# A change to a kernel

A Trainium2 kernel in raw Bass. Each change is traced through the code before it is run; then its result is given, and at the end why.

## The inputs

From the reference program:

~~~python
kernel_name = 'mk_seq_postln_d1_jaxref_r4_9dc92a'
_drawn_inputs = setup_inputs
def setup_inputs(seed: int=0):
    np.random.seed(seed)
    _w = jnp.asarray
    def _L0_attn_setup():
        import jax, jax.numpy as jnp
        import numpy as np
        D_MODEL = 256
        D_STATE = 64
        EXPAND = 2
        D_INNER = D_MODEL * EXPAND
        DT_RANK = 32
        B, L = (4, 1024)
        key = jax.random.key(seed)
        ks = jax.random.split(key, 8)
        s = lambda fan_in: 1.0 / np.sqrt(fan_in)
        return {'x': jax.random.normal(ks[0], (B, L, D_MODEL), dtype=jnp.float32), 'W_in': jax.random.uniform(ks[1], (2 * D_INNER, D_MODEL), minval=-s(D_MODEL), maxval=s(D_MODEL)), 'conv_w': jax.random.uniform(ks[2], (D_INNER, 1, 4), minval=-s(4), maxval=s(4)), 'conv_b': jax.random.uniform(ks[3], (D_INNER,), minval=-s(4), maxval=s(4)), 'W_x': jax.random.uniform(ks[4], (DT_RANK + 2 * D_STATE, D_INNER), minval=-s(D_INNER), maxval=s(D_INNER)), 'W_dt': jax.random.uniform(ks[5], (D_INNER, DT_RANK), minval=-s(DT_RANK), maxval=s(DT_RANK)), 'b_dt': jax.random.uniform(ks[6], (D_INNER,), minval=-s(DT_RANK), maxval=s(DT_RANK)), 'W_out': jax.random.uniform(ks[7], (D_MODEL, D_INNER), minval=-s(D_INNER), maxval=s(D_INNER))}
    _L0_attn_in = _L0_attn_setup()
    def _L0_ffn_setup():
        import jax, jax.numpy as jnp
        import numpy as np
        E = 16
        K = 4
        NG = 4
        TG = 2
        SCALE = 2.5
        NORM_TOPK = True
        H = 256
        I = 128
        SH_I = I * 2
        B, S = (2, 512)
        key = jax.random.key(seed)
        ks = jax.random.split(key, 9)
        def w(k, shape, fan_in):
            return jax.random.normal(k, shape, jnp.float32) * (1.0 / np.sqrt(fan_in))
        return {'hidden_states': jax.random.normal(ks[0], (B, S, H), jnp.float32), 'gate_w': w(ks[1], (E, H), H), 'gate_bias': jnp.zeros((E,), jnp.float32), 'Wg': w(ks[2], (E, I, H), H), 'Wu': w(ks[3], (E, I, H), H), 'Wd': w(ks[4], (E, H, I), I), 'Ws_g': w(ks[5], (SH_I, H), H), 'Ws_u': w(ks[6], (SH_I, H), H), 'Ws_d': w(ks[7], (H, SH_I), SH_I)}
    _L0_ffn_in = _L0_ffn_setup()
    _d = {'L0_attn_x': _L0_attn_in['x'], 'L0_attn_W_in': _L0_attn_in['W_in'], 'L0_attn_conv_w': _L0_attn_in['conv_w'], 'L0_attn_conv_b': _L0_attn_in['conv_b'], 'L0_attn_W_x': _L0_attn_in['W_x'], 'L0_attn_W_dt': _L0_attn_in['W_dt'], 'L0_attn_b_dt': _L0_attn_in['b_dt'], 'L0_attn_W_out': _L0_attn_in['W_out'], 'L0_ffn_gate_w': _L0_ffn_in['gate_w'], 'L0_ffn_gate_bias': _L0_ffn_in['gate_bias'], 'L0_ffn_Wg': _L0_ffn_in['Wg'], 'L0_ffn_Wu': _L0_ffn_in['Wu'], 'L0_ffn_Wd': _L0_ffn_in['Wd'], 'L0_ffn_Ws_g': _L0_ffn_in['Ws_g'], 'L0_ffn_Ws_u': _L0_ffn_in['Ws_u'], 'L0_ffn_Ws_d': _L0_ffn_in['Ws_d']}
    _x0 = _d['L0_attn_x']
    _d['L0_attn_x'] = jax.random.normal(jax.random.fold_in(jax.random.key(seed), 1), (2, 2048, 256), dtype=_x0.dtype)
    del _x0
    return _d
def setup_inputs(seed=0):
    import zlib
    import numpy as np
    out = dict(_drawn_inputs(seed))
    spreads = {'L0_ffn_gate_bias': (0.0, 0.1)}
    factors = {'L0_attn_W_x': 6.592, 'L0_attn_W_dt': 6.322, 'L0_attn_b_dt': 5.03}
    for name, (base, spread) in spreads.items():
        noise = np.random.default_rng([zlib.crc32(name.encode()), seed]).standard_normal(out[name].shape)
        drawn = base * np.exp(spread * noise) if base else spread * noise
        out[name] = jnp.asarray(drawn.astype(out[name].dtype))
    for name, factor in factors.items():
        out[name] = (out[name] * factor).astype(out[name].dtype)
    return out
~~~

## The kernel

This version passes the check below. Parts that the changes do not touch are left out, as marked.

~~~python
import concourse.bass as bass
from concourse import mybir
from contextlib import ExitStack
P = 128
F32 = mybir.dt.float32
F32R = mybir.dt.float32r
BF16 = mybir.dt.bfloat16
I32 = mybir.dt.int32
ALU = mybir.AluOpType
ACT = mybir.ActivationFunctionType
AX_X = mybir.AxisListType.X
EPS = 1e-5
# ... lines 13 to 18 left out
def mamba_moe(nc, x_tok, x_T, w_in_T, conv_w, conv_b, w_x_T, w_dt_T, b_dt, w_out_T,
# ... lines 20 to 22 left out
    R = w_dt_T.shape[0]
    TAPS = conv_w.shape[2]
    E, _, I = wg_T.shape
# ... lines 26 to 28 left out
    SUB = T // P
    KD, KI, KS = D // P, DI // P, SH // P
    NG = 4
    EG = E // NG
    ROW = D + 2 * E
# ... lines 34 to 40 left out
    LISTED = (EARLY, NTILES - EARLY)
    CUTS = (2, 3)
# ... lines 43 to 49 left out
    with ExitStack() as ctx:
# ... lines 51 to 54 left out
        psum = ctx.enter_context(nc.psum_tensor("psum", [P, 8, T], F32))
        res = sb("res", [P, N // P, D])
        ident = sb("ident", [P, P])
# ... lines 58 to 71 left out
        row = [sb(f"row{i}", [P, SUB, ROW]) for i in range(2)]
        row_id = [sb(f"row_id{i}", [P, SUB, TOP], I32) for i in range(2)]
        NSEG = CLASSES * E
        row_flat = [row[i][:, :, :].rearrange("p b r -> p (b r)") for i in range(2)]
# ... lines 76 to 124 left out
        before = p1sb("before", [P, NG, NG])
# ... lines 126 to 148 left out
        row.append(p1sb("row2", [P, SUB, ROW]))
        row_id.append(p1sb("row_id2", [P, SUB, TOP], I32))
        wout = p1sb("wout", [P, KI, D])
        ROWS = len(row)
# ... lines 153 to 180 left out
        wsgu_f = sh[:, :, :]
        wdt_f = sg[0:KDT, 0, :]
        names = """w_in_x0_in w_in_x1_in w_in_z0_in w_in_z1_in w_x_in w_dt_in w_out_in gate_in w_sgu_in w_sd_in consts_in bias_in
            win_h win_l wdt_h wdt_l wdt_step gw_h gw_l wsgu_h wsgu_l
            ones_ready keep_one keep_ready pre_zero pool_set id_ready tri_ready before_ready const_ready
            xT_in xtok_in x_hi_done x_lo_done x_mm z_mm x_evac z_evac halo_in halo_step halo_done conv_step halo_added
            xc_done m_done
            wx_mm dt_hi dt_lo dt_ones wdt_mm abs_done exp_done ln_done sp_done y_done
            wout_mm ln_in bn bn_mv norm_step norm_ready x1_done xt_mm x1T_h x1T_l
            logit_mm logit_out gate_mm gate_sum gate_exp route_step place_step sel_done rank_mm routed sent0 sent1 sent2
            sgu_mm ssilu h_done sd_mm res_done
            raw_in0 raw_in1 table_step table_mm table_done pad_at_done pad_ready pads_out w_high w_low w_stored gu_hi_in d_hi_in
            tile_in0 tile_in1 tile_in2 tile_in3 t_mm t_h t_l gu_mm g_silu e_mul at_mm a_h a_l y_mm
            y_evac y_id_done y_sent0_0 y_sent1_0 y_sent2_0 y_sent3_0 y_sent4_0 y_sent5_0 y_sent0_1 y_sent1_1 y_sent2_1 y_sent3_1
            y_in0 y_in1 y_in2 y_in3 y_in4 y_in5 y_in6 y_in7 y_in8 y_in9 y_in10 y_in11
            pair_in0 pair_in1 pair_step pair_added pair_used0 pair_used1 y_paired y_total
            cut_done
            token_no_ready pick_step picked o_bn o_agg o_norm o_ready o_done o_done_dve stored""".split()
        s = {n: sem(n) for n in names}
        def at_least_alone(eng, name, n):
            if isinstance(n, int):
                return at_least(eng, name, n)
            n = eng.to_reg(n)
            eng.wait_ge(s["ones_ready"], 1)
            eng.wait_ge(s[name], n)
        def at_least(eng, name, n):
            if isinstance(n, int) and n <= 0:
                return
            eng.wait_ge(s[name], n)
        TABLE_STEPS = (17, 29)
        def table_bank(h, i):
            at = (3 * SUB + 1) * E + i * LISTED[h]
            return psum[0:1, (2, 3)[h], at:at + LISTED[h]]
        NQ = NTILES // SUB
        MOST_TILES = (N * TOP + E * (P - 1)) // P
        def tiles_of(q):
            return min(SUB, MOST_TILES - SUB * q)
        assert 0 < tiles_of(NQ - 1)
        def quad(j, u):
            return RING * j + u, u % RING, j + u // RING, u % 2
        def table_values(eng, table, q, most):
            return nc.values_load_multi_w_load_instructions(
                table[0:1, bass.ds(SUB * q, SUB)], engines=(eng.engine,), min_val=0, max_val=most,
                skip_runtime_bounds_check_because="the table is clamped to these bounds")[1]
        def quads_done(tokens):
            return min(-(-(-(-(tokens * TOP + E * (P - 1)) // P)) // SUB), NQ)
        def is_first(j, u):
            return isinstance(j, int) and j == 0 and u == 0
        EQS = EARLY // SUB
        HQ = quads_done((HT - 1) * T)
        NB = NTILES // SUB // RING
        HG = HT + 1
        assert EQS < HQ and NT - HG >= 2
        def half_of(j, u):
            return int((j if isinstance(j, int) else j.min_val) * RING + u >= HQ)
        def each_quad(iteration):
            for q in range(NQ):
                iteration(0, q)
        BESIDE = SUB * HG
        HALF_QUADS = (22, 23, 25, 26, 28, 29, 31, 32, 34, 35)
        SUM_QUADS = (22, 24, 25, 27, 28, 30, 31, 33, 34, 35)
        PAIRS_LOADED = (24, 25, 27, 28, 30, 31, 33, 34)
# ... lines 243 to 249 stand in the diff
        assert [len(v) for v in PICKED.values()] == [2, 1]
        FIRST_NORM, EARLY_NORMED = 29, 8
        NORMS = ((0, EARLY_NORMED), (EARLY_NORMED, BESIDE), (BESIDE, SUB * (NT - 1)), (SUB * (NT - 1), SUB * NT))
        SLOTS = (0, EARLY_NORMED, 0, SUB * (NT - 1) - BESIDE)
        NORM_FIRST = {NQ - 2: (3, 4), NQ - 1: (4, 7)}
        NORM_BEHIND = {NQ - 5: (0, 1), NQ - 4: (1, 2), NQ - 3: (2, 3), NQ - 1: (7, 8)}
        assert all(a + n[1] - n[0] <= NORMED for a, n in zip(SLOTS, NORMS))
        assert 2 * sum(q < FIRST_NORM for q in SUM_QUADS[1:]) >= EARLY_NORMED
        ACT_NORMED = SUB * NT - 2
        STORED = ((0, 8), (8, 14), (14, 20), (20, 24), (24, 28))
        STORES = len(STORED) + 2
        RINGS = (len(EARLY_OUT), len(LATE_OUT))
        def out_slot(q):
            return q % RINGS[0] if q < HQ else (q - HQ) % RINGS[1]
        def out_buffer(q):
            return (EARLY_OUT if q < HQ else LATE_OUT)[out_slot(q)]
        def y_left(eng, q):
            if q < 0:
                return
            h = half_of(0, q)
            at_least(eng, f"y_sent{out_slot(q)}_{h}", 16 * SUB * ((q - HQ * h) // RINGS[h] + 1))
        def out_free(eng, q):
            if q < HQ:
                y_left(eng, q - RINGS[0])
            elif q < HQ + 2:
                at_least(eng, "table_done", 4)
                at_least(eng, f"sent{q - HQ}", 16 * SUB * TOP * len(range(q - HQ, NT, ROWS)))
            elif q < HQ + RINGS[1]:
                for early in range(HQ - RINGS[0], HQ):
                    if EARLY_OUT[out_slot(early)] is LATE_OUT[out_slot(q)]:
                        y_left(eng, early)
            else:
                y_left(eng, q - RINGS[1])
        def results_sent(eng, h, end):
            for b in range(RINGS[h]):
                at_least(eng, f"y_sent{b}_{h}", 16 * SUB * len(range(HQ * h + b, min(end, SENT), RINGS[h])))
        def pick_of(q, n):
            at = tiles_in[:, q - SENT, :, :].rearrange("p b r -> p (b r)")
            return at[:, n * SUB * P:(n + 1) * SUB * P].rearrange("p (b t) -> p b t", t=P)
        def late_slot(b):
            return b - SUB * HG
        def sum_of(g, i):
            return psum[:, SUM_BANKS[g - HG][i // 2], (i % 2) * D:(i % 2 + 1) * D]
        GU_COLS, D_COLS = KD * 2 * I, D
        GU_PIECES, PIECES = E * GU_COLS // WCOLS, (E * GU_COLS + E * D_COLS) // WCOLS
        def piece(i, gu, d):
            if i < GU_PIECES:
                n = WCOLS // GU_COLS
                return gu[:, i * n:(i + 1) * n, :, :].rearrange("p e k i -> p (e k i)")
            n, i = WCOLS // D_COLS, i - GU_PIECES
            return d[:, i * n:(i + 1) * n, :].rearrange("p e d -> p (e d)")
        RAW_FIRST = E // 2
        PIECES_OF = [(0, 1, 2), (3, 4, 5), (6, 7), (8, 9), (10,), (11,)] + [()] * (NT - 6)
        AHEAD = [2 if t < 2 else 1 for t in range(NT)]
        assert sum(map(len, PIECES_OF)) == PIECES
        UP = slice(0, 2)
        def x_turned(q, k):
            return psum[:, 2 if k == 0 else 1 if q == 0 else 5, :]
        TABLE_TILE = HT + 2
        GU_FREE, D_FREE = (5, 13), 8
        LATE_RANKS, LATE_SIZES, LATE_TABLE = 0, 3, 5
        SETTLED = 5
# ... lines 312 to 316 left out
        DT_BANK = 2
# ... lines 318 to 332 left out
        def _(sp_):
# ... lines 334 to 338 left out
            def load_tok(t):
                at_least(sp_, "x1_done", SUB * t)
# ... lines 341 to 352 left out
            with nc.allow_non_contiguous_dma(reason="one row of 512 biases, once"):
# ... lines 354 to 384 left out
            def rows_sent(tiles):
                for i in range(ROWS):
                    at_least(sp_, f"sent{i}", 16 * SUB * TOP * len(range(i, tiles, ROWS)))
# ... lines 388 to 420 left out
            def load_weights_down():
                at_least(sp_, "wout_mm", 2 * NT)
                at_least(sp_, "sent2", 16 * SUB * TOP * len(range(2, NT, ROWS)))
# ... lines 424 to 456 left out
            def load_late(blocks):
                for b in blocks:
# ... lines 459 to 471 left out
            for first, end in zip((0, *CUTS), (*CUTS, SUB)):
                results_sent(sp_, 1, quads_done((NT - 1) * T + end * P))
                load_late(LAST_BLOCKS[first:end])
            for b in LAST_BLOCKS[0:2]:
# ... lines 476 to 483 left out
        def _(pool):
            nc.gpsimd.memset(ident[:, :], 0.0).then_inc(s["pool_set"], 1)
            pool.wait_ge(s["pool_set"], 1)
            nc.gpsimd.affine_select(out=ident[:, :], in_=ident[:, :], compare_op=ALU.not_equal, fill=1.0,
# ... lines 488 to 530 left out
            def send(t, blocks=range(SUB)):
                at_least_alone(pool, "routed", t + 1)
                at_least_alone(pool, "x1_done", SUB * (t + 1))
                for b in blocks:
                    for k in range(TOP):
                        nc.gpsimd.indirect_dma_start(
                            out=x_buf, out_offset=bass.IndirectOffsetOnAxis(ap=row_id[t % ROWS][:, b, k:k + 1], axis=0),
                            in_=row[t % ROWS][:, b, :], in_offset=None).then_inc(s[f"sent{t % ROWS}"], 16)
# ... lines 539 to 583 left out
                at_least_alone(pool, "y_evac", q + 1)
                at_least_alone(pool, "y_id_done", 2 * (SUB * q + tiles_of(q)))
                for i in range(tiles_of(q)):
                    nc.gpsimd.indirect_dma_start(
                        out=y_buf, out_offset=bass.IndirectOffsetOnAxis(ap=y_ids[:, q % IDS, i:i + 1], axis=0),
                        in_=y_sent[:, i, :], in_offset=None, bounds_check=TOP * N - 1, oob_is_err=False) \
                      .then_inc(s[f"y_sent{out_slot(q)}_{half_of(j, u)}"], 16)
            at_least(pool, "wout_mm", 2 * NT)
            nc.gpsimd.iota(token_no[:, :], pattern=[[1, P]], base=LAST_BLOCKS[-1] * P, channel_multiplier=0,
                           allow_small_or_imprecise_dtypes=True).then_inc(s["token_no_ready"], 1)
            each_quad(send_results)
        def split_mm(pe, o, w_hi, w_lo, v_hi, v_lo, start, stop):
            pe.matmul(o, w_hi, v_hi, start=start, stop=False)
            pe.matmul(o, w_hi, v_lo, start=False, stop=False)
            return pe.matmul(o, w_lo, v_hi, start=False, stop=stop)
        @block.tensor
        def _(pe):
            def project(o, t, j):
                for k in range(KD):
                    mm = split_mm(pe, o, win_hi[:, k, j * P:(j + 1) * P], win_lo[:, k, j * P:(j + 1) * P],
                                  x_hi[:, k, :], x_lo[:, k, :], k == 0, k == KD - 1)
                return mm
            def x_proj(t, c):
                if c == 0:
                    at_least(pe, "x_lo_done", t + 1)
                at_least(pe, "conv_step", HALO * (KI * t + c - 1))
                project(psum[:, x_bank(c), :], t, c).then_inc(s["x_mm"], 1)
            def z_proj(t, c):
                if c == 0:
                    at_least(pe, "dt_lo", t)
                elif c == 1:
                    at_least(pe, "gate_sum", t - 1)
                    at_least(pe, "routed", t - 2)
                else:
                    at_least(pe, "z_evac", KI * t + c - 1)
                project(psum[:, z_bank(c), :], t, KI + c).then_inc(s["z_mm"], 1)
            def dt_in(t):
                at_least(pe, "z_evac", KI * t + KI - 1)
                for c in range(KI):
                    at_least(pe, "xc_done", KI * t + c + 1)
                    mm = pe.matmul(psum[0:3 * R, DT_BANK, :], wx[:, c, :], xc[:, c, :],
                                   start=c == 0, stop=c == KI - 1)
                mm.then_inc(s["wx_mm"], 1)
            def dt_out(t, chunks):
                at_least(pe, "dt_lo", t + 1)
                at_least(pe, "x1T_l", KD * t)
                for c in chunks:
                    if c == 2 and 0 < t < NT - 1:
                        at_least(pe, "sp_done", PAIRS * t + 1)
                    elif c == 2 and t > 0:
                        at_least(pe, "conv_step", HALO * KI * NT)
                        at_least(pe, "halo_in", KI * NT)
                    pe.matmul(psum[:, dt_bank(t, c), :], wdt[:, c * P:(c + 1) * P], dt[:, :],
                              start=True, stop=True).then_inc(s["wdt_mm"], 1)
            def out_proj_by_pairs(t):
                if 0 < t < NT - 1:
                    at_least(pe, "sp_done", PAIRS * (t + 1))
                for i in range(PAIRS):
                    at_least(pe, "y_done", PAIRS * t + i + 1)
                    for b in range(SUB):
                        o = psum[:, 4 + b // 2, (b % 2) * D:(b % 2 + 1) * D]
                        for c in (2 * i, 2 * i + 1):
                            mm = pe.matmul(o, m[:, c, b * P:(b + 1) * P], wout[:, c, :], start=c == 0 and b % 2 == 0,
# ... lines 647 to 657 stand in the diff
                at_least(pe, "x1_done", SUB * (t + 1))
                for k in range(KD):
                    for b in range(SUB):
                        mm = pe.transpose(psum[:, 4 + k, b * P:(b + 1) * P], row[t % ROWS][:, b, k * P:(k + 1) * P], ident[:, :])
                    mm.then_inc(s["xt_mm"], 1)
            def gate(t):
                if t == 0:
                    pe.wait_ge(s["gw_h"], 1)
                    pe.wait_ge(s["gw_l"], 1)
                at_least(pe, "x1T_l", KD * (t + 1))
                at_least(pe, "z_evac", KI * min(t + 2, NT))
                if t == NT - 1:
                    at_least(pe, "routed", t)
                o = psum[0:2 * E, 3, :]
                for k in range(KD):
                    pe.matmul(o, gw_split[:, k, :], x1T_hi[:, k, :], start=k == 0, stop=False)
                    mm = pe.matmul(o, gw_split[:, k, :], x1T_lo[:, k, :], start=False, stop=k == KD - 1)
                mm.then_inc(s["logit_mm"], 1)
            def gate_turn(t):
                at_least(pe, "logit_out", t + 1)
                for b in range(SUB):
                    mm = pe.transpose(psum[:, 3, b * 2 * E:(b + 1) * 2 * E], logits[:, b * P:(b + 1) * P],
                                      ident[0:2 * E, 0:2 * E])
                mm.then_inc(s["gate_mm"], 1)
            def shared_up(t, i):
                at_least(pe, "res_done", 2 * t)
                at_least(pe, "h_done", KS * t + i)
                for j in range(2):
                    c = slice(j * SH + i * P, j * SH + (i + 1) * P)
                    for k in range(KD):
                        mm = split_mm(pe, psum[:, 6 + j, :], wsgu_hi[:, k, c], wsgu_lo[:, k, c],
                                      x1T_hi[:, k, :], x1T_lo[:, k, :], k == 0, k == KD - 1)
                mm.then_inc(s["sgu_mm"], 1)
            def ranks(t, logits_read):
                at_least(pe, "sel_done", t + 1)
                at_least(pe, "routed", t)
                at_least(pe, "gate_sum", logits_read)
                first, end = 2 * SUB * E, (3 * SUB + 1) * E
                pe.matmul(psum[:, 3, first:end], tri[:, :], sel_5[:, :, :].rearrange("p b e -> p (b e)"),
                          start=True, stop=False)
                for b in range(SUB):
                    mm = pe.matmul(psum[:, 3, first + (b + 1) * E:end].rearrange("p (b e) -> p b e", e=E), ones[:, :],
                                   sel[:, b:b + 1, :].to_broadcast([P, SUB - b, E]), start=False, stop=b == SUB - 1)
                if t == NT - 1:
                    at = end
                    for b in range(CUTS[-1]):
                        n = sum(cut > b for cut in CUTS)
                        mm = pe.matmul(psum[:, 3, at + (len(CUTS) - n) * E:at + len(CUTS) * E]
                                       .rearrange("p (b e) -> p b e", e=E), ones[:, :],
                                       sel[:, b:b + 1, :].to_broadcast([P, n, E]), start=b == 0, stop=b == CUTS[-1] - 1)
                mm.then_inc(s["rank_mm"], 1)
            def shared_down(t, blocks=range(SUB)):
                at_least(pe, "h_done", KS * (t + 1))
                for b in blocks:
                    o = psum[:, 6 + b // 2, (b % 2) * D:(b % 2 + 1) * D]
                    for c in range(KS):
                        mm = pe.matmul(o, sh[:, c, b * P:(b + 1) * P], wsd[:, c, :], start=c == 0, stop=c == KS - 1)
                    if b % 2:
                        mm.then_inc(s["sd_mm"], 1)
            def table_mm(h):
                at_least(pe, "table_step", sum(TABLE_STEPS[:h + 1]))
                if h == 0:
                    at_least(pe, "dt_lo", NT)
                for i, v in enumerate((tile_ef, tile_row)):
                    mm = pe.matmul(table_bank(h, i), v[:, :], ident[:, 0:LISTED[h]], start=True, stop=True)
                mm.then_inc(s["table_mm"], 1)
            def first_tile():
                x_proj(1, 0)
                dt_out(0, range(0, 2))
                x_proj(1, 1)
                dt_out(0, range(2, KI))
                z_proj(1, 0)
                z_proj(1, 1)
                x_proj(1, 2)
                x_proj(1, 3)
                at_least(pe, "sp_done", 1)
                spin(11, 4)
                pe.wait_ge(s["w_out_in"], 16)
                out_proj_by_pairs(0)
# ... lines 737 to 743 stand in the diff
                x_proj(t + 1, 0)
                dt_out(t, range(0, 2))
                if t > 1:
                    shared_down(t - 2, range(2, SUB))
                gate_turn(t - 1)
                x_proj(t + 1, 1)
                z_proj(t + 1, 0)
                dt_out(t, range(2, KI))
                shared_up(t - 1, 0)
                if t > 1:
                    ranks(t - 2, t)
                x_proj(t + 1, 2)
                out_proj_by_pairs(t)
                z_proj(t + 1, 1)
                shared_up(t - 1, 1)
                x_proj(t + 1, 3)
                z_proj(t + 1, 2)
                z_proj(t + 1, 3)
                shared_down(t - 1, range(0, 2))
                transposes(t)
                dt_in(t + 1)
                gate(t)
            def spin(n, bank=SPARE_BANK):
                for _ in range(n):
                    pe.matmul(psum[:, bank, 0:P], ident[:, :], ident[:, :], start=True, stop=True)
            pe.wait_ge(s["id_ready"], 1)
            at_least(pe, "x_hi_done", 1)
            spin(5)
            pe.wait_ge(s["win_h"], 1)
            pe.wait_ge(s["win_l"], 1)
            for c in range(2):
                x_proj(0, c)
            pe.wait_ge(s["win_h"], 2)
            pe.wait_ge(s["win_l"], 2)
            for c in range(2):
                z_proj(0, c)
            pe.wait_ge(s["win_h"], 3)
            pe.wait_ge(s["win_l"], 3)
            x_proj(0, 2)
            pe.wait_ge(s["win_h"], 4)
            pe.wait_ge(s["win_l"], 4)
            z_proj(0, 2)
            x_proj(0, 3)
            z_proj(0, 3)
            spin(7)
            pe.wait_ge(s["w_x_in"], 48)
            dt_in(0)
            pe.wait_ge(s["wdt_h"], 1)
            pe.wait_ge(s["wdt_l"], 1)
            pe.wait_ge(s["dt_ones"], 1)
            first_tile()
            pe.wait_ge(s["tri_ready"], 1)
            pe.wait_ge(s["ones_ready"], 1)
            pe.wait_ge(s["wsgu_h"], 1)
            pe.wait_ge(s["wsgu_l"], 1)
            pe.wait_ge(s["w_sd_in"], 16)
            for t in range(1, NT - 1):
                tile(t)
            def tile_experts(q):
                return table_values(pe, tile_e, q, E - 1)
            def turn_x(j, u, ks=range(KD)):
                q, slot, turn, par = quad(j, u)
                at_least(pe, f"tile_in{slot}", 16 * (SUB * turn + tiles_of(q)))
                for k in ks:
# ... lines 808 to 811 left out
                    for i in range(tiles_of(q)):
                        mm = pe.transpose(x_turned(q, k)[:, i * P:(i + 1) * P],
                                          tiles_in[:, slot, i, k * P:(k + 1) * P], ident[:, :])
                    mm.then_inc(s["t_mm"], 1)
            def gate_up(j, u, experts):
                q, slot, turn, par = quad(j, u)
                if is_first(j, u):
                    at_least(pe, "gu_hi_in", 48)
                    at_least(pe, "w_low", PIECES)
                at_least(pe, "t_l", KD * (q + 1))
                at_least(pe, "e_mul", q)
                for i, e in enumerate(experts[:tiles_of(q)]):
                    o = psum[:, UP.start + i // 2, (i % 2) * 2 * I:(i % 2 + 1) * 2 * I]
                    r = slice(i * P, (i + 1) * P)
                    for k in range(KD):
                        w_hi, w_lo = (w[:, bass.ds(e, 1), k, :].squeeze(1) for w in (ew_gu_hi, ew_gu_lo))
                        pe.matmul(o, t_hi[par][:, k, r], w_hi, start=k == 0, stop=False)
                        pe.matmul(o, t_hi[par][:, k, r], w_lo, start=False, stop=False)
                        mm = pe.matmul(o, t_lo[par][:, k, r], w_hi, start=False, stop=k == KD - 1)
                mm.then_inc(s["gu_mm"], 1)
            def turn_act(j, u):
                q, slot, turn, par = quad(j, u)
                at_least(pe, "e_mul", q + 1)
                at_least(pe, "a_l", q)
                for i in range(tiles_of(q)):
                    mm = pe.transpose(psum[:, 4, i * P:(i + 1) * P], e_act[:, i, :], ident[:, :])
                mm.then_inc(s["at_mm"], 1)
            def down(j, u, experts):
                q, slot, turn, par = quad(j, u)
                if is_first(j, u):
                    at_least(pe, "d_hi_in", 32)
                    at_least(pe, "res_done", 2 * NT)
                at_least(pe, "a_l", q + 1)
                at_least(pe, "y_evac", q)
                for i, e in enumerate(experts[:tiles_of(q)]):
                    o = psum[:, 6 + i // 2, (i % 2) * D:(i % 2 + 1) * D]
                    r = slice(i * P, (i + 1) * P)
                    w_hi, w_lo = (w[:, bass.ds(e, 1), :].squeeze(1) for w in (ew_d_hi, ew_d_lo))
                    pe.matmul(o, a_hi[:, r], w_hi, start=True, stop=False)
                    pe.matmul(o, a_hi[:, r], w_lo, start=False, stop=False)
                    mm = pe.matmul(o, a_lo[:, r], w_hi, start=False, stop=True)
                mm.then_inc(s["y_mm"], 1)
            def residuals(blocks):
                for b in blocks:
                    pe.matmul(sum_of(b // SUB, b % SUB), ident[:, :], res[:, b, :], start=b % 2 == 0, stop=False)
            def iteration(j, u):
                q = u
                if q + 2 < NQ:
                    turn_x(j, u + 2)
                if q == 1:
                    shared_down(NT - 1)
                    turn_act(j, u)
                if q >= 1:
                    down(j, u - 1, tile_experts(q - 1))
                experts = tile_experts(q + 1) if q + 1 < NQ else None
                if q == NQ - 1:
                    residuals(MOST_BLOCKS[0:2])
                if q != 1:
                    turn_act(j, u)
                if q == 0:
                    shared_up(NT - 1, 1)
                if q + 1 < NQ:
                    gate_up(j, u + 1, experts)
                if q == LATE_TABLE:
                    table_mm(1)
                if q == LATE_RANKS:
                    ranks(NT - 1, NT)
            t = NT - 1
            shared_down(t - 2, range(2, 3))
            dt_out(t, range(0, 2))
            shared_down(t - 2, range(3, SUB))
            gate_turn(t - 1)
            dt_out(t, range(2, KI))
            table_mm(0)
            shared_up(t - 1, 0)
            ranks(t - 2, t)
            out_proj_by_pairs(t)
# ... lines 889 to 904 stand in the diff
                for n, b in enumerate(PICKED[q]):
                    at_least(pe, "picked", 2 * (q - SENT) + n + 1)
                    for i in range(tiles_of(q)):
                        pe.matmul(sum_of(b // SUB, b % SUB), pick_of(q, n)[:, i, :], out_buffer(q)[:, i, :],
                                  start=q == SENT and n == 0 and i == 0, stop=False)
            def late_sums(blocks):
                for b in blocks:
                    u = late_slot(b)
                    if b in UNPAIRED:
                        at_least(pe, f"y_in{u}", 16)
                    else:
                        at_least(pe, "y_paired", PAIRED.index(b) + 1)
                    rows = TOP if b in UNPAIRED else TOP // 2
                    for k in range(rows):
                        mm = pe.matmul(sum_of(b // SUB, b % SUB), ident[:, :], y_in[u][:, k, :], start=False,
                                       stop=b % 2 == 1 and k == rows - 1)
                    mm.then_inc(s["y_total"], 1)
            residuals(MOST_BLOCKS[2:8])
            down(0, NQ - 1, tile_experts(NQ - 1))
            picked_sums(SENT)
            picked_sums(SENT + 1)
            late_sums(MOST_BLOCKS[0:4])
            residuals(LAST_BLOCKS[0:2])
            for b in LAST_BLOCKS[2:4]:
                pe.matmul(sum_of(b // SUB, b % SUB), ident[:, :], res[:, b, :], start=False, stop=False)
            late_sums(MOST_BLOCKS[4:8])
            late_sums(LAST_BLOCKS)
        @block.scalar
        def _(act):
            A = nc.scalar.activation
            def split_x(t):
                at_least(act, "xT_in", 16 * (t + 1))
                at_least(act, "x_mm", KI * t)
                at_least(act, "z_mm", KI * t)
                A(x_hi[:, :, :], xT[:, :, :], ACT.Copy).then_inc(s["x_hi_done"], 1)
            def conv_in(t, chunks):
                for c in chunks:
                    at_least(act, "x_mm", KI * t + c + 1)
                    at_least(act, "halo_done", t + 1)
                    at_least(act, "m_done", KI * (t - 1) + c + 1)
                    at_least(act, "wx_mm", t)
                    A(xc[:, c, :], psum[:, x_bank(c), :], ACT.Identity, bias=cbias[:, c:c + 1],
                      scale=taps[:, c, HALO:HALO + 1]).then_inc(s["x_evac"], 1)
                    A(halo_x[:, c, :], psum[:, x_bank(c), T - HALO:T], ACT.Copy).then_inc(s["halo_in"], 1)
            def silu_z(t, chunks):
                for c in chunks:
                    at_least(act, "z_mm", KI * t + c + 1)
                    at_least(act, "m_done", KI * (t - 1) + c + 1)
                    A(zs[:, c, :], psum[:, z_bank(c), :], ACT.Silu).then_inc(s["z_evac"], 1)
            def silu_xc(t, chunks):
                for c in chunks:
                    at_least(act, "halo_added", PAIRS * t + c // 2 + 1)
                    A(xc[:, c, :], xc[:, c, :], ACT.Silu).then_inc(s["xc_done"], 1)
            def dt_high(t):
                at_least(act, "wx_mm", t + 1)
                at_least(act, "wdt_mm", KI * t)
                A(dt[0:3 * R, :], psum[0:3 * R, DT_BANK, :], ACT.Copy).then_inc(s["dt_hi"], 1)
            def abs_part(t, chunks):
                for c in chunks:
                    at_least(act, "wdt_mm", KI * t + c + 1)
                    at_least(act, "y_done", PAIRS * t)
                    A(sp[:, c, :], psum[:, dt_bank(t, c), :], ACT.Abs).then_inc(s["abs_done"], 1)
# ... lines 967 to 973 left out
            def normalize(t):
                at_least(act, "norm_ready", t + 1)
                at_least(act, f"sent{t % ROWS}", 16 * SUB * TOP * (t // ROWS))
                at_least(act, "res_done", 2 * (t - ROWS + 1))
                for b in range(SUB):
                    A(row[t % ROWS][:, b, 0:D], xtok[:, b, :], ACT.Identity, bias=shift[:, b:b + 1],
                      scale=rstd[:, b:b + 1]).then_inc(s["x1_done"], 1)
# ... lines 981 to 1177 left out
        def _(dve):
# ... lines 1179 to 1283 left out
            def norm_var(t):
                at_least(dve, "x1_done", SUB * t)
# ... lines 1286 to 1306 left out
            def residual_half(t, h):
                at_least(dve, "x1_done", SUB * (t + 1))
                at_least(dve, "sd_mm", 2 * t + h + 1)
                V.scalar_tensor_tensor(res[:, bass.ds(t * SUB + 2 * h, 2), :], row[t % ROWS][:, 2 * h:2 * h + 2, 0:D], 2.0,
# ... lines 1311 to 1432 left out
            def weights_to_rows(t):
                at_least(dve, f"sent{t % ROWS}", 16 * SUB * TOP * (t // ROWS))
                seen("route_step")
                mark(V.scalar_tensor_tensor(row[t % ROWS][:, :, D:D + E], wsel[:, :, :], SCALE,
                                            nabove[:, :].unsqueeze(2).to_broadcast([P, SUB, E]),
                                            ALU.mult, ALU.mult), "route_step")
            def slots_to_rows(t):
                at_least(dve, f"sent{t % ROWS}", 16 * SUB * TOP * (t // ROWS))
                seen("route_step")
                mark(V.scalar_tensor_tensor(row[t % ROWS][:, :, D + E:ROW], slots[:, :, :], float(TOP * T * t),
# ... lines 1443 to 1472 left out
            def place_ids(t):
                seen("place_step")
                V.tensor_scalar(row_id[t % ROWS][:, :, :], pos8[:, :, 0:TOP], 1.0, None, ALU.subtract).then_inc(s["routed"], 1)
# ... lines 1476 to 1513 left out
            def second_sizes():
                V.tensor_copy(pad_at[:, :], counts[0:1, NT, :]).then_inc(s["pad_at_done"], 1)
                at_least(dve, "table_mm", 1)
                at_least(dve, "sent0", 16 * SUB * TOP * len(range(0, NT, ROWS)))
# ... lines 1518 to 1710 left out
            V.tensor_scalar(wdt[bias, :], f32(wdt[bias, :]), ident[bias, 3 * R:3 * R + 1], None, ALU.mult) \
             .then_inc(s["wdt_step"], 1)
            dve.wait_ge(s["wdt_step"], 2)
            V.scalar_tensor_tensor(wdt[bias, :], wdt_f[bias, :], ident[bias, 3 * R + 1:3 * R + 2], f32(wdt[bias, :]),
# ... lines 1715 to 1764 left out
            def aggregate(blocks):
                for b in blocks:
# ... lines 1767 to 1910 left out
            group_cap(r)
            for b in range(SUB):
                norm_mean(t, b)
            pick_kept(r)
            norm_var(t)
            pick_top(r)
            root_bits(var[:, :], half_bits[:, :], "norm_step")
            choose_compare(r)
            root_guess(rstd[:, :], half_bits[:, :], "norm_step")
            choose_place(r)
            root_z(var[:, :], **root)
            choose_above(r)
            root_h(**root_of)
            choose_order(r)
            root_once(**root_of)
            shared_act(r, 1)
            root_h(**root_of)
            choose_ties(r)
            root_series(root_z_[:, :], root_h_[:, :], "norm_step")
            choose_sel(r)
            root_series_end(root_z_[:, :], root_h_[:, :], "norm_step")
            weigh_chosen(r)
            root_last(**root)
            slot_chosen(r)
            norm_shift(t)
            weight_sum(r)
            at_least(dve, "w_stored", 16 * PIECES)
            for k in range(KD):
                turned_low(0, 0, k)
            weight_guard(r)
            slots_to_rows(r)
            weight_norm(r)
            weights_to_rows(r)
            residual(r)
            x1T_low(t)
            place(r)
            turned_low(0, 1, 0)
            shared_act(t, 0)
            turned_low(0, 1, 1)
            gate_logits(t)
            route(t)
            each_quad(iteration)
            for i in range(len(SUM_QUADS), BLOCK_PAIRS):
                first_two(i)
                third(i)
                sum_pair(i)
            def pair(b):
                u = late_slot(b)
                at_least(dve, f"y_in{u}", 16)
                V.tensor_tensor(y_in[u][:, 0:2, :], y_in[u][:, 0:2, :], y_in[u][:, 2:4, :], ALU.add) \
                 .then_inc(s["y_paired"], 1)
            def total_stats(b):
                at_least(dve, "y_total", b - SUB * HG + 2 - b % 2)
                V.bn_stats(o_stats[:, stat_slot(b), :], sum_of(b // SUB, b % SUB)).then_inc(s["o_bn"], 1)
            for b in MOST_BLOCKS[0:4]:
                pair(b)
            aggregate(range(BESIDE - 2, BESIDE))
            norm_begin(1)
            norm_middle(1)
            norm_end(1)
            for b in MOST_BLOCKS[4:8]:
                if b in PAIRED:
                    pair(b)
            for b in MOST_BLOCKS[0:4]:
                total_stats(b)
            for b in LAST_BLOCKS:
                pair(b)
            for b in MOST_BLOCKS[4:8]:
                total_stats(b)
            aggregate(MOST_BLOCKS)
            norm_begin(2)
            norm_middle(2)
            norm_end(2)
            for b in LAST_BLOCKS:
                total_stats(b)
            aggregate(LAST_BLOCKS)
            norm_begin(3)
            norm_middle(3)
            norm_end(3)
            dve.wait_ge(s["o_ready"], len(NORMS))
            first, end = NORMS[-1]
            for b in range(ACT_NORMED, end):
                i = b - first
                V.tensor_scalar(res[:, b, :], sum_of(b // SUB, b % SUB),
                                o_rstd[(len(NORMS) - 1) % 2][:, i:i + 1], o_shift[(len(NORMS) - 1) % 2][:, i:i + 1],
                                ALU.mult, ALU.add).then_inc(s["o_done_dve"], 1)
_ORDER = ("x_tok x_T w_in_T conv_w conv_b w_x_T w_dt_T b_dt w_out_T gate_w_T gate_bias "
          "wg_T wu_T wd_T ws_g_T ws_u_T ws_d_T").split()
def kernel(L0_attn_x, L0_attn_W_in, L0_attn_conv_w, L0_attn_conv_b, L0_attn_W_x, L0_attn_W_dt, L0_attn_b_dt,
           L0_attn_W_out, L0_ffn_gate_w, L0_ffn_gate_bias, L0_ffn_Wg, L0_ffn_Wu, L0_ffn_Wd, L0_ffn_Ws_g,
           L0_ffn_Ws_u, L0_ffn_Ws_d):
    import numpy as np
    import concourse.bacc as bacc
    from concourse import mybir as mb
    from concourse.bass_utils import run_bass_kernel_spmd
    x = np.asarray(L0_attn_x)
    batch, seq, d = x.shape
    x = x.reshape(batch * seq, d)
    per_channel = lambda v: np.asarray(v).reshape(-1, 128).T
    laid = {
        "x_tok": x, "x_T": x.T,
        "w_in_T": np.asarray(L0_attn_W_in).T,
        "conv_w": np.asarray(L0_attn_conv_w).reshape(-1, 128, 4).transpose(1, 0, 2),
        "conv_b": per_channel(L0_attn_conv_b),
        "w_x_T": np.asarray(L0_attn_W_x).T,
        "w_dt_T": np.asarray(L0_attn_W_dt).T,
        "b_dt": per_channel(L0_attn_b_dt),
        "w_out_T": np.asarray(L0_attn_W_out).T,
        "gate_w_T": np.asarray(L0_ffn_gate_w).T,
        "gate_bias": np.asarray(L0_ffn_gate_bias).reshape(1, -1),
        "wg_T": np.asarray(L0_ffn_Wg).transpose(0, 2, 1),
        "wu_T": np.asarray(L0_ffn_Wu).transpose(0, 2, 1),
        "wd_T": np.asarray(L0_ffn_Wd).transpose(0, 2, 1),
        "ws_g_T": np.asarray(L0_ffn_Ws_g).T,
        "ws_u_T": np.asarray(L0_ffn_Ws_u).T,
        "ws_d_T": np.asarray(L0_ffn_Ws_d).T,
    }
    nc = bacc.Bacc("TRN2", target_bir_lowering=False, num_devices=1)
    arrays, args = {}, []
    for name in _ORDER:
        a = np.ascontiguousarray(laid[name])
        arrays[f"in_{name}"] = a
        args.append(nc.dram_tensor(f"in_{name}", a.shape, mb.dt.from_np(a.dtype), kind="ExternalInput").ap())
    out = nc.dram_tensor("out_dram", x.shape, mb.dt.from_np(x.dtype), kind="ExternalOutput").ap()
    mamba_moe(nc, *args, out, seq)
    got = run_bass_kernel_spmd(nc, [arrays], core_ids=[0]).results[0]["out_dram"]
    return got.reshape(batch, seq, d)
~~~

## The check

Each version is built for the chip and then run in the instruction-level simulator with its race detector on. The run must end, and the outputs must be finite and agree with the reference within bounds. A version can fail by a data race, a semaphore race, a deadlock, NaN or inf, wrong values, a read of memory that it has not written, or a refusal by the build. The simulator fills memory that was never written with NaN and refuses most reads of bytes that still belong to an earlier tile. The race detector takes semaphore waits and drains, with what follows from them, as order. Queue order serves between TensorE's matmuls and transposes, except in the row-tile case below; on another engine it does not order a compute instruction's write after an earlier compute instruction's read, whatever the distance. It also counts as data races, when nothing orders them, two engines on one PSUM bank and 32-partition quadrant, reads included; two matmuls from different row tiles of one tiling mode into one bank and quadrant; and two Pool instructions in which different Q7 cores both read or both write the same 16 partitions, the cores being counted from each operand's start partition. A wait on an engine's compute instruction covers its earlier compute instructions. Most reads of SBUF or PSUM bytes last written under another tensor's name are refused, padding included.

## Change 1, to the kernel above

~~~diff
--- before.py
+++ after.py
@@ -243,7 +243,7 @@
         BLOCK_PAIRS = BESIDE // 2
         LATE_BLOCKS = range(SUB * HG, SUB * NT)
         MOST_BLOCKS, LAST_BLOCKS = LATE_BLOCKS[:-SUB], LATE_BLOCKS[-SUB:]
-        UNPAIRED = ()
+        UNPAIRED = LAST_BLOCKS[3:4]
         PAIRED = [b for b in LATE_BLOCKS if b not in UNPAIRED]
         PICKED = {q: [b for b in reversed(LAST_BLOCKS) if quads_done((b + 1) * P) > q] for q in range(NQ - 2, NQ)}
         SENT = NQ - len(PICKED)
@@ -647,11 +647,12 @@
                                            stop=c == KI - 1 and b % 2 == 1)
                         if b % 2 and i == PAIRS - 1:
                             mm.then_inc(s["wout_mm"], 1)
-            def first_transposes():
-                for b in range(SUB):
-                    at_least(pe, "x1_done", b + 1)
+            def block_transposes(t, blocks=range(SUB)):
+                for b in blocks:
+                    at_least(pe, "x1_done", SUB * t + b + 1)
                     for k in range(KD):
-                        mm = pe.transpose(psum[:, 4 + k, b * P:(b + 1) * P], row[0][:, b, k * P:(k + 1) * P], ident[:, :])
+                        mm = pe.transpose(psum[:, 4 + k, b * P:(b + 1) * P], row[t % ROWS][:, b, k * P:(k + 1) * P],
+                                          ident[:, :])
                         if b == SUB - 1:
                             mm.then_inc(s["xt_mm"], 1)
             def transposes(t):
@@ -737,7 +738,7 @@
                 z_proj(1, 2)
                 z_proj(1, 3)
                 spin(16, 6)
-                first_transposes()
+                block_transposes(0)
                 dt_in(1)
                 gate(0)
             def tile(t):
@@ -889,16 +890,18 @@
             shared_up(t - 1, 1)
             at_least(pe, "table_done", 2)
             turn_x(0, 0)
-            shared_down(t - 1)
-            transposes(t)
+            shared_down(t - 1, range(0, 3))
+            block_transposes(t)
+            shared_down(t - 1, range(3, SUB))
             ranks(t - 1, t)
             turn_x(0, 1, range(0, 1))
             at_least(pe, "x1T_l", KD * NT)
             shared_up(t, 0)
             gate(t)
             turn_x(0, 1, range(1, KD))
+            first_experts = tile_experts(0)
             gate_turn(t)
-            gate_up(0, 0, tile_experts(0))
+            gate_up(0, 0, first_experts)
             each_quad(iteration)
             def picked_sums(q):
                 at_least(pe, "y_evac", q + 1)
~~~

### Trace

1. The diff, hunk by hunk.
   - `UNPAIRED = LAST_BLOCKS[3:4]` replaces `()`. This touches `PAIRED`, the branch in `late_sums`, the loops over `pair`, the buffers `y_in[u]`, and the semaphores `y_in{u}` and `y_paired`.
   - `first_transposes()` becomes `block_transposes(t, blocks)`. It reads `row[t % ROWS]`, writes PSUM banks 4 and 5, waits on `x1_done` and increments `xt_mm`.
   - The call in `first_tile` becomes `block_transposes(0)`.
   - In the tail, `shared_down(t - 1)` is split into blocks 0 to 2 and block 3 (banks 6 and 7, `sd_mm`), with `block_transposes(t)` between them in place of `transposes(t)`.
   - `tile_experts(0)` moves ahead of `gate_turn(t)` and is kept in `first_experts`.

2. Numbers for the first hunk. The inputs give N = 2 * 2048 = 4096 tokens. The names `y_in0` to `y_in11` give 12 late slots. With NT = 8 and SUB = 4 (T = 512), `LATE_BLOCKS` ends at 32 and `SUB * HG` = 20. So `MOST_BLOCKS` is 20..27, `LAST_BLOCKS` is 28..31, `UNPAIRED` holds block 31, and `late_slot(31)` = 11. `PAIRED` is 20..30, with indices 0 to 10.

3. TensorE on these blocks, in `late_sums`. For block 20 it waits for `y_paired` >= 1 and adds rows 0 and 1. For block 27 it waits for 8, and for block 30 it waits for 11. For block 31 the branch is now `at_least(pe, f"y_in{u}", 16)` with u = 11 and `rows = TOP`. `pair` folds rows 2:4 into 0:2 and `TOP // 2` rows cover the result, so TOP = 4. Four matmuls then read `y_in[11][:, 0, :]` to `y_in[11][:, 3, :]`. `stop` falls on k = 3 and `y_total` still rises once, so `total_stats(31)` waits for 31 - 20 + 2 - 1 = 12, which is reached.

4. Does VectorE leave block 31 alone now? Its calls to `pair` run in this order:
   - `for b in MOST_BLOCKS[0:4]: pair(b)`, four calls.
   - `for b in MOST_BLOCKS[4:8]: if b in PAIRED: pair(b)`, four calls, with a filter.
   - `for b in LAST_BLOCKS: pair(b)`, four calls, with no filter, and no hunk changes it.

   So `pair(31)` still runs. It waits only for `y_in11` >= 16. It then executes `V.tensor_tensor(y_in[u][:, 0:2, :], y_in[u][:, 0:2, :], y_in[u][:, 2:4, :], ALU.add)`, which writes rows 0 and 1 of slot 11, and it raises `y_paired` to 12.

5. Is that write ordered with the TensorE reads of rows 0 and 1 of the same slot?
   - Write before read would need TensorE to wait for `y_paired` >= 12, or for an increment of a later VectorE compute instruction. Its highest wait is 11, from block 30, which covers pair 30 and everything before it, but not the next VectorE instruction.
   - Read before write would need VectorE to wait, before `pair(31)`, for something issued after the block 31 matmuls. Its printed waits between `each_quad(iteration)` and that point are `y_total` up to 4, from `total_stats` on blocks 20 to 23, and `y_in` values. The first `y_total` value that covers block 31 is 12, and it is waited for only in a later loop.
   - The shared `y_in11` wait orders both engines after the load and not against each other.

   The Trainium skill, in the architecture overview, says that engines run in parallel and synchronize only through semaphores. Nothing printed joins these two accesses, so this is an unordered SBUF read and write on different engines.

6. What the values would be. If VectorE is first, rows 0 and 1 hold r0+r2 and r1+r3, and TensorE adds r2 and r3 again, so block 31 is wrong. If TensorE reads all four rows first, the sum is right. The value depends on timing, but the missing order does not.

7. `block_transposes(0)` in the first tile. The waits are `SUB * 0 + b + 1` = 1, 2, 3, 4 and the source is `row[0]`, the same as the removed lines. `xt_mm` rises twice, at b = 3 for k = 0 and 1. It closes as identical.

8. `block_transposes(7)`, with ROWS = 3 and 7 % 3 = 1, reads `row[1]`. The waits are 29, 30, 31, 32. ScalarE `normalize` issues block b with one `x1_done` increment each, so each wait covers exactly the block read. Could a transpose overwrite banks 4 and 5 while output projection sums are still being read? `x1_done` = 29 follows `norm_ready` >= 8, which needs the statistics of all four blocks of tile 7 in `xtok`. The lines that drain those banks are left out. `normalize` itself reads `xtok` and not PSUM, so the later increments guard no bank read.

9. Could the split `shared_down(6)` deadlock? Block 3, and so `sd_mm` = 14, now follows `x1_done` = 32. That needs `norm_ready` = 8 from `norm_shift(t)`. In the printed VectorE tail `norm_shift(t)` precedes `residual(r)`, whose second half needs `sd_mm` 14. `normalize(7)` waits for `res_done` >= 2 * (7 - 3 + 1) = 10, which is tiles 0 to 4. It also waits for `sent1` to cover tiles 1 and 4. None of these needs block 3 of tile 6, so no cycle appears.

10. Accumulation in bank 7. Block 2 completes both its matmuls before the transposes. Block 3 then starts with `start=True` on other columns. That clears bits and not data, and block 2 accumulates no further. The transposes go to banks 4 and 5. `sd_mm` still rises after blocks 1 and 3. It closes.

11. `first_experts`: the load of `tile_e` follows `at_least(pe, "table_done", 2)`, which stands before `turn_x(0, 0)`. The only thing now between load and use is `gate_turn(t)`, which takes no register values. It closes on the printed lines.

12. Weighing. The transposes, the split and the earlier table load show no fault. The pairing hunk changes only the TensorE side of block 31. The VectorE loop over `LAST_BLOCKS` still rewrites `y_in[11][:, 0:2, :]` while TensorE reads it, with no wait either way. The missing order holds on every schedule, whereas wrong numbers depend on timing and would show only at the output comparison. The race detector should therefore report a data race on slot 11 first.

Verdict before the run: it fails with a data race (chance of passing: 3 in 100).

### Result

The version failed with a data race.

~~~text
RaceCondition: Single-core race (core 0)
READ(y_in11) without proper synchronization with prior op WRITE(y_in11) which is DVE instruction #1075, but this READ is only synchronized with DVE instructions through #1074.
Prior Instruction I-16313 : DVE TensorTensor wait:S[y_in11]>=16 out=[dt.float32@y_in11_set:[[1024, 128], [1, 512]]] in=[dt.float32@y_in11_set:[[1024, 128], [1, 512]], dt.float32@y_in11_set+512:[[1024, 128], [1, 512]]] op=AluOpType.add  update:S[y_paired]++1
Current Instruction I-10192 :  PE Matmult wait:S[y_in11]>=16 out=[dt.float32@psum_set+2304:[[4096, 128], [1, 256]]] in=[dt.float32@y_in11_set:[[1024, 128], [1, 256]], dt.float32@ident_set:[[128, 128], [1, 128]]] start_tensor_calc=False stop_tensor_calc=False tile_size=(128, 128) tile_position=(0, 0) 
~~~

## Trying a fix

Steps 4 and 5 found it: the message's DVE TensorTensor, instruction #1075, is `pair(31)` on `y_in11`; the PE Matmult for block 31 is covered only through #1074. The unfiltered `LAST_BLOCKS` loop needs the `PAIRED` filter, which keeps `UNPAIRED` and its four-row sum.

~~~diff
--- before.py
+++ after.py
@@ -1978,5 +1978,6 @@
                 total_stats(b)
             for b in LAST_BLOCKS:
-                pair(b)
+                if b in PAIRED:
+                    pair(b)
             for b in MOST_BLOCKS[4:8]:
                 total_stats(b)
~~~

With the filter VectorE never touches slot 11, so the four matmuls read the loaded rows behind `y_in11` >= 16. `y_paired` ends at 11, the highest value that `late_sums` waits for, and `y_total` still reaches 12. The remaining risk is a left-out line that counts on `y_paired` 12, or a fault of the moved transposes that this race hid; steps 8 to 11 make the latter unlikely. Chance of passing: 90 in 100.

The patched version passed the check.

The pass confirms the cause and the cure: VectorE no longer writes slot 11, and TensorE's own four-row sum agrees with the reference. The filter adds no wait and keeps every hunk of the change. No omitted line turned out to need `y_paired` 12. The moved transposes and the early `tile_experts(0)` passed together with it, so no run tested either alone; the patched version was not run on a chip.

## Why change 1 failed

The rule comes from the Trainium skill's overview: engines run in parallel and synchronize only through semaphores. Two engines that wait for the same load are each ordered after it, not against each other.

In the kernel before the change `UNPAIRED` was empty, so TensorE waited for `y_paired` >= 12 before block 31, and that wait covered `pair(31)`.

A chip would be exposed too (not run).

The trace in hindsight. The forecast was right. Steps 4 and 5 decided it and hold: the unfiltered `pair(31)`, and TensorE's highest `y_paired` wait of 11 against a write that makes the twelfth increment.

Recounted: slot 31 - 20 = 11, `y_total` 31 - 20 + 2 - 1 = 12, earlier `y_total` waits up to 4 (blocks 22 and 23), `x1_done` 29 to 32, `res_done` 10.

Step 8 left the draining of banks 4 and 5 to omitted lines. Step 9's search for a cycle covered printed lines only. The patched version keeps `block_transposes`, the split `shared_down` and `first_experts`, so its pass settles those doubts for the simulator.

To carry over. When a change exempts one block from an in-place step and makes its consumer wait on the load instead, check every producer loop that can reach that block for the same exemption. One such loop without the filter leaves a write that the consumer no longer waits for; a loop that never reaches the block, as `MOST_BLOCKS[0:4]` here, needs none.
